# A change to a kernel

A Trainium2 kernel in raw Bass. Each change is traced through the code before it is run; then its result is given, and at the end why.

## The inputs

The reference program's inputs, by name, type and shape:

~~~text
L0_attn_x: float32 [4, 2048, 256]
L0_attn_Wq: float32 [256, 256]
L0_attn_Wk: float32 [256, 256]
L0_attn_Wv: float32 [256, 256]
L0_attn_Wb: float32 [16, 256]
L0_attn_Wo: float32 [256, 256]
L0_attn_conv_q: float32 [256, 4]
L0_attn_conv_k: float32 [256, 4]
L0_attn_conv_v: float32 [256, 4]
L0_attn_o_norm_w: float32 [16]
L0_ffn_gate_w: float32 [32, 256]
L0_ffn_gate_bias: float32 [32]
L0_ffn_expert_gate: float32 [32, 128, 256]
L0_ffn_expert_up: float32 [32, 128, 256]
L0_ffn_expert_down: float32 [32, 256, 128]
L0_ffn_shared_gate: float32 [256, 256]
L0_ffn_shared_up: float32 [256, 256]
L0_ffn_shared_down: float32 [256, 256]
L1_attn_A_log: float32 [16]
L1_attn_B: float32 [16, 256]
L1_attn_C: float32 [256, 16]
L1_attn_D: float32 [256]
L1_attn_W_delta: float32 [256, 256]
L1_attn_b_delta: float32 [256]
L1_ffn_weight: float32 [256, 256]
L1_ffn_bias: float32 [256]
~~~

## The kernel

This version passes the check below. Parts that the changes do not touch are left out, as marked.

~~~python
import concourse.bass as bass
from concourse import mybir
from contextlib import ExitStack
B, D, H, HD = 4, 256, 16, 16
P = 128
G = D // P
TB = 128
CH = 32
NC = TB // CH
N = B * TB
KC = 4
HIST = KC - 1
E, EG, TOPG, TOPK, SCALING = 32, 4, 2, 8, 2.5
EI = 128
SHARED = 2
NS = 16
# ... lines 17 to 23 stand in the diff
TAKEN = -3.0e38
LOG_EXP = "natural_log_exp_and_others"
TILE_BANKS = {"T": (3,), "GU": (4, 5, 6), "YT": (7,)}
ALONE_BANKS = {"T": (3, 0), "GU": (4, 5, 6, 1), "YT": (7, 2)}
LAG, LEAD = 3, 3
EARLY = 16
class Ring:
    def __init__(self, full, empty):
        self.full, self.empty = full, empty
        self.used, self.place, self.turn = [0] * len(full), {}, {}
    def take(self, name, i, banks):
        turn = self.turn.get(banks, 0)
        bank = banks[turn % len(banks)]
        self.turn[banks] = turn + 1
        self.place[name, i] = bank, self.used[bank]
        self.used[bank] += 1
        return self.place[name, i]
    def filled(self, engine, name, i):
        bank, use = self.place[name, i]
        engine.wait_ge(self.full[bank], use + 1)
        return bank
    def emptied(self, engine, name, i):
        bank, use = self.place[name, i]
        engine.wait_ge(self.empty[bank], use + 1)
class Steps:
    def __init__(self, sem):
        self.sem, self.n = sem, 0
    def did(self, instruction):
        instruction.then_inc(self.sem, 1)
        self.n += 1
    def wait(self, engine, back=0):
        engine.wait_ge(self.sem, self.n - back)
class Share:
    def __init__(self, run, per, of):
        self.run, self.per, self.of, self.at, self.done = run, per, of, 0, 0
    def __call__(self, weight):
        self.at += weight
        want = self.at * self.per // self.of
        self.run(want - self.done)
        self.done = want
def stages(j, NB):
    on = {s: j + ahead for s, ahead in (("A", 2), ("B", 1), ("C", 0), ("P", -1)) if 0 <= j + ahead < NB}
    if "P" in on and on["P"] + 1 in (NB * 11 // 16, NB):
        on["H"] = int(on["P"] + 1 == NB)
    return on
def network_kernel(nc, x, wproj, wo, wdelta, wb_state, wgate, wc_state, wshared, wexp, wquant, sel,
                   ident, heads, mean, drow, brow, gbrow, convw, onorm, alog, bdelta, lower, out):
    T = x.shape[1]
    NB = T // TB
    HALVES = 2
    FIRST = NB * 11 // 16
    NR = 3
    CAP = B * FIRST * TB + TILE
    NTH = [B * TB * blocks * TOPK // TILE + E - 1 for blocks in (FIRST, NB - FIRST)]
    NT = sum(NTH)
    NQ = -(-max(NTH) // P)
    NY = 6
    SPARE = NY * TILE
    ROWS = E * CAP + E * TILE
    xs = [nc.dram_tensor(f"scr_xs{h}", [ROWS, ROW], F32, kind="Internal").ap() for h in range(HALVES)]
    ys = [nc.dram_tensor(f"scr_ys{h}", [SPARE + blocks * B * TB * TOPK, D], F32, kind="Internal").ap()
          for h, blocks in enumerate((FIRST, NB - FIRST))]
    x1s = nc.dram_tensor("scr_x1", [NB, P, NC * D], F32, kind="Internal").ap()
    with ExitStack() as ctx:
        first = ctx.enter_context(ExitStack())
        def sb(name, shape, dt=F32):
            return ctx.enter_context(nc.sbuf_tensor(name, shape, dt))
        def sb1(name, shape, dt=F32):
            return first.enter_context(nc.sbuf_tensor(name, shape, dt))
        def sem(name):
            return ctx.enter_context(nc.semaphore(name))
        identity = sb("identity", [P, P])
        w_quant = sb("w_quant", [P, G, D])
        one_col = sb("one_col", [P, 1])
        zero_col = sb("zero_col", [P, 1])
        eps_col = sb("eps_col", [P, 1])
        eps5_col = sb("eps5_col", [P, 1])
        least_col = sb("least_col", [P, 1])
        less_col = sb("less_col", [P, 1])
        a_neg = sb("a_neg", [P, 1])
        a_log = sb("a_log", [P, 1])
        idx = sb("idx", [P, NR, NC, TOPK], I32)
        row_ids = sb("row_ids", [P, NC, TOPK])
# ... lines 107 to 124 left out
        zeros = sb("zeros", [P, 2 * ROW])
# ... lines 126 to 164 left out
        before = sb1("before", [P, P])
# ... lines 166 to 187 left out
        xn_r = sb1("xn_r", [P, NR, NC, ROW])
        silu_s = sq_o[:, 0:N]
        oh1 = tu[:, 1].rearrange("p i k -> p (i k)").rearrange("p (c k e) -> p c k e", c=NC, k=TOPK)
        first.close()
        NX, NW, NX3, NH, NRT = 6, 7, 4, 5, 18
        SL = (NTH[1] + LAG - 30) // (FIRST - 2)
        xt = sb("xt", [P, NX, 2, ROW])
# ... lines 195 to 199 left out
        hit = sb("hit", [P, 4, TOPK])
        hit_of = sb("hit_of", [P, 4, 2, TOPK])
# ... lines 202 to 208 left out
        yg = sb("yg", [P, NG, TOPK + 1, D])
# ... lines 210 to 287 left out
        s_xt = [sem(f"s_xt{n}") for n in range(NX)]
# ... lines 289 to 311 left out
        SENT = NC * TOPK
# ... lines 313 to 322 left out
        def _(pe):
# ... lines 324 to 435 left out
            def route_turn(p, g):
                pe.wait_ge(s_xn["route"], p + 1)
                turn_rows("RT", p, xn_r[:, p % NR, :, 0:D], g)
# ... lines 439 to 575 left out
            def turn_tile(t):
                pe.wait_ge(s_xt[t % NX], 16 * (t // NX + 1))
                bank = into("T", t)
                for k in range(G):
                    for r in range(2):
                        last = pe.transpose(ps[:, bank, k * TILE + r * P:k * TILE + (r + 1) * P],
                                            xt[:, t % NX, r, k * P:(k + 1) * P], identity[:])
# ... lines 583 to 756 left out
        def _(sp):
# ... lines 758 to 805 left out
            def load_tile(t):
                h, n = (0, t) if t < NTH[0] else (1, t - NTH[0])
                at = sp.value_load(tab[n // P:n // P + 1, h, n % P:n % P + 1], min_val=0, max_val=ROWS - TILE)
                if t >= NX:
                    ring.filled(sp, "T", t - NX)
                    sp.wait_ge(s_route, (t - NX) // 2 + 1)
                sp.dma_start(xt[:, t % NX].rearrange("p r d -> p (r d)"),
                             xs[h][bass.ds(at, TILE), :].rearrange("(p r) d -> p (r d)", r=2))\
                    .then_inc(s_xt[t % NX], 16)
# ... lines 815 to 837 left out
            def load_rows(n):
# ... lines 839 to 849 left out
                at = SPARE + (n - h * NC * FIRST) * P * TOPK
                sp.dma_start(yg[:, n % NG, 0:TOPK, :].rearrange("p k d -> p (k d)"),
                             ys[h][at:at + P * TOPK, :].rearrange("(p k) d -> p (k d)", k=TOPK))\
                    .then_inc(s_yg[n % NG], 16)
                sp.dma_start(yg[:, n % NG, TOPK, :], x1s[i][:, c * D:(c + 1) * D]).then_inc(s_yg[n % NG], 16)
# ... lines 855 to 858 left out
            slots(NTH[0] + 9 + NX)
# ... lines 860 to 883 left out
        def _(pool):
            def send_rows(i, c, k):
                if c == 0 and k == 0:
                    pool.wait_ge(s_idx, i + 1)
                sent = (NC * i + c) * TOPK + k
# ... lines 889 to 891 left out
                nc.gpsimd.indirect_dma_start(
                    xs[int(i >= FIRST)][:, :], bass.IndirectOffsetOnAxis(idx[:, i % NR, c, k:k + 1], 0),
                    xn_r[:, i % NR, c, :], None).then_inc(s_scat[sent % 2], 16)
# ... lines 895 to 904 left out
            EVERY = NTH[0] // (BESIDE * NC * TOPK)
            for i in range(NB - BESIDE):
                for c in range(NC):
                    for k in range(TOPK):
                        send_rows(i, c, k)
            for t in range(NT):
                store_tile(t)
                n = t // EVERY
                if t % EVERY == EVERY - 1 and n < BESIDE * NC * TOPK:
                    send_rows(NB - BESIDE + n // (NC * TOPK), n // TOPK % NC, n % TOPK)
        @block.scalar
        def _(act):
# ... lines 917 to 932 left out
            def route_rows(p):
                if p >= NR:
                    scattered(act, SENT * (p - NR + 1))
                rows("route", p, xn_r[:, p % NR, :, 0:D], x_res[:, p % 2])
# ... lines 937 to 1227 left out
                if i == FIRST - 2:
                    slots(NT)
                if i:
                    store(i - 1)
            quant_turns(NB - 1)
            store(NB - 1)
        @block.vector
        def _(dve):
            V = nc.vector
            sA, sB, sP, sT, s3, sQ, sI = (Steps(s) for s in (s_dA, s_dB, s_dP, s_dT, s_d3, s_dq, s_init))
            sR = Steps(s_dR)
            def norm_stats(src, ph, st):
                for c in range(NC):
                    st.did(V.bn_stats(stats[ph][:, c, :], src[:, c, :]))
                st.wait(dve)
                for c in range(NC):
                    V.bn_aggr(mv[ph][:, c, :], stats[ph][:, c, :]).then_inc(s_var[ph], 1)
            def offsets(ph, i):
                dve.wait_ge(s_std[ph], i + 1)
                V.scalar_tensor_tensor(off[ph][:], mv[ph][:, :, 0], -1.0, std[ph][:], ALU.mult, ALU.mult)\
                    .then_inc(s_off[ph], 1)
            def normalize(dst, src, ph, i, st):
                dve.wait_ge(s_std[ph], i + 1)
                for c in range(NC):
                    last = V.tensor_scalar(dst[:, c, :], src[:, c, :], mv[ph][:, c, 0:1],
                                           std[ph][:, c:c + 1], ALU.subtract, ALU.mult)
                    if c < NC - 1:
                        st.did(last)
                return last
            def quantize(qa, qb, qc, n, st, between=None):
                def blk(t):
                    return t.rearrange("p (n q) -> p n q", q=QB)
                def per_block(k):
                    return qs[:, 0:n, k:k + 1].broadcast_to([P, n, QB])
                st.did(V.tensor_scalar(qb.bitcast(I32), qa.bitcast(I32), 0x7FFFFFFF, None, ALU.bitwise_and))
                st.wait(dve)
                st.did(V.tensor_reduce(qs[:, 0:n, 0], blk(qb), AX.X, ALU.max))
                st.wait(dve)
                if between:
                    between(1)
                st.did(V.tensor_scalar(qs[:, 0:n, 1], qs[:, 0:n, 0], 1.0 / 7.5, 1e-30, ALU.mult, ALU.max))
                st.wait(dve)
                st.did(V.reciprocal(qs[:, 0:n, 2], qs[:, 0:n, 1]))
                st.wait(dve)
                st.did(V.tensor_tensor(blk(qb), blk(qa), per_block(2), ALU.mult))
                st.wait(dve)
                if between:
                    between(1)
                st.did(V.tensor_scalar(qc.bitcast(I32), qb.bitcast(I32), 0x7F800000, None, ALU.bitwise_and))
                st.wait(dve)
                st.did(V.tensor_scalar(qc, qc, 1.0, STEP_MAGIC, ALU.max, ALU.mult))
                st.wait(dve)
                if between:
                    between(1)
                st.did(V.tensor_tensor(qa, qb, qc, ALU.add))
                st.wait(dve)
                st.did(V.tensor_tensor(qa, qa, qc, ALU.subtract))
                st.wait(dve)
                if between:
                    between(1)
                st.did(V.tensor_tensor(qb, qa, qb, ALU.subtract))
                st.wait(dve)
                st.did(V.scalar_tensor_tensor(qb, qb, 16 * STEP_MAGIC, qc, ALU.mult, ALU.is_equal))
                st.wait(dve)
                if between:
                    between(1)
                st.did(V.tensor_tensor(qb, qb, qc, ALU.mult))
                st.wait(dve)
                st.did(V.scalar_tensor_tensor(qa, qb, -1.0 / (8 * STEP_MAGIC), qa, ALU.mult, ALU.add))
                st.wait(dve)
                if between:
                    between(1)
                return V.tensor_tensor(blk(qa), blk(qa), per_block(1), ALU.mult)
            V.memset(zeros[:], 0.0).then_inc(s_init, 1)
            sI.n = 1
            sI.did(V.memset(raw[:, :, :, TB:TB + HIST], 0.0))
            sI.did(V.memset(eps_col[:], 1e-6))
            sI.did(V.memset(eps5_col[:], 1e-5))
            sI.did(V.memset(one_col[:], 1.0))
            sI.did(V.memset(zero_col[:], 0.0))
# ... lines 1308 to 1313 stand in the diff
            dve.wait_ge(s_const, ALL_CONST)
            dve.wait_ge(s_aneg, 1)
            sI.wait(dve)
            sI.did(V.tensor_scalar(a_neg[:], a_neg[:], -1.0, None, ALU.mult))
            for g in range(G):
                sI.did(V.tensor_scalar(w_o[:, g, :], w_o[:, g, :], o_norm[:], None, ALU.mult))
            sI.did(V.tensor_reduce(eye[:], identity[:].rearrange("p (q t) -> p t q", t=CH), AX.X, ALU.add))
            sI.did(V.tensor_reduce(s_mask[:], ones_head[:].rearrange("p (q t) -> p t q", t=2 * HD), AX.X, ALU.add))
            sI.did(V.tensor_tensor_scan(upto[:], ones_all[:], identity[:], zero_col[:], ALU.mult, ALU.add))
            sI.did(V.memset(caps[:], float(CAP)))
            sI.wait(dve)
            sI.did(V.tensor_tensor_scan(m_incl[:], ones_all[:, 0:CH], eye[:], zero_col[:], ALU.mult, ALU.add))
            sI.did(V.tensor_copy(par[:], s_mask[:].rearrange("p (e m) -> p e m", e=2)[:, :, 0]))
            sI.did(V.tensor_tensor(before[:], upto[:], identity[:], ALU.subtract))
            sI.did(V.tensor_reduce(tile_no[:, 0:1], upto[:], AX.X, ALU.add))
            sI.did(V.tensor_tensor_scan(ecap1[:], ones_all[:, 0:E], caps[:], zero_col[:], ALU.mult, ALU.add))
            sI.wait(dve)
            sI.did(V.tensor_tensor(m_strict[:], m_incl[:], eye[:], ALU.subtract))
            sI.did(V.tensor_scalar(tile_no[:, 0:1], tile_no[:, 0:1], -1.0, float(P), ALU.mult, ALU.add))
            sI.did(V.tensor_scalar(ecap1[:], ecap1[:], 1.0 - CAP, None, ALU.add))
            sI.wait(dve)
            for n in range(1, NQ):
                sI.did(V.tensor_scalar(tile_no[:, n:n + 1], tile_no[:, 0:1], float(n * P), None, ALU.add))
            sI.did(V.tensor_scalar(id_base[:], tile_no[:, 0:1], float(TOPK), float(SPARE - 1), ALU.mult, ALU.add))
            for c in range(NC):
                sI.did(V.tensor_tensor_scan(row_ids[:, c, :], ones_all[:, 0:TOPK], ones_all[:, 0:TOPK], zero_col[:],
                                            ALU.mult, ALU.add))
            for r in range(2):
                for n in range(NY):
                    sI.did(V.tensor_scalar(spare[:, n, r:r + 1], tile_no[:, 0:1], 2.0, float(n * TILE + r),
                                           ALU.mult, ALU.add))
                sI.did(V.tensor_scalar(in_tile[:, r:r + 1], tile_no[:, 0:1], 2.0, float(r + 1), ALU.mult, ALU.add))
            sI.wait(dve)
            for c in range(NC):
                sI.did(V.tensor_scalar(row_ids[:, c, :], row_ids[:, c, :], float(c * P * TOPK), None, ALU.add))
            sI.wait(dve)
            flat_ids = row_ids[:].rearrange("p c k -> p (c k)")
            sI.did(V.tensor_tensor(flat_ids, flat_ids, id_base[:].broadcast_to([P, NC * TOPK]), ALU.add))
            sI.wait(dve)
            dve.sem_inc(s_ready, 1)
            def pre_means(i):
                dve.wait_ge(s_x, 64 * (i + 1))
                norm_stats(x_in, "pre", sA)
            def pre_rows(i):
                offsets("pre", i)
            def tap(i, n, k):
                if k == 0:
                    ring.emptied(dve, f"PROJ{n}", i)
                else:
                    tapped[n]()
                dst = conv[:, n, :].rearrange("p (b t) -> p b t", b=B)
                last = V.scalar_tensor_tensor(dst, raw[:, n, :, k:k + TB], conv_w[:, n // G, n % G, k:k + 1], dst,
                                              ALU.mult, ALU.add)
                if k < HIST - 1:
                    sA.did(last)
                    at = sA.n
                    tapped[n] = lambda: dve.wait_ge(s_dA, at)
                else:
                    last.then_inc(s_conv, 1)
            tapped = {}
            def taps(i, *ns):
                for k in range(HIST):
                    for n in ns:
                        tap(i, n, k)
            def query_rows(i):
                dve.wait_ge(s_norm, 2 * (i + 1))
                if i >= 2:
                    dve.wait_ge(s_r, NC * (i - 1))
                sA.did(V.scalar_tensor_tensor(nq[:, i % 2, 1], conv[:, 0:G, :], HD ** -0.5, sq[:, 0:G, :],
                                              ALU.mult, ALU.mult))
            def key_rows(i):
                dve.wait_ge(s_silu, 6 * i + 4)
                V.tensor_tensor(conv[:, G:2 * G, :], conv[:, G:2 * G, :], sq[:, G:2 * G, :], ALU.mult)\
                    .then_inc(s_kn, 1)
                ring.emptied(dve, "PROJ6", i)
                ring.emptied(dve, "PROJ7", i)
                dve.wait_ge(s_kn, i + 1)
                V.scalar_tensor_tensor(nq[:, i % 2, 0], conv[:, G:2 * G, :], -1.0, beta[:], ALU.mult, ALU.mult)\
                    .then_inc(s_nq, 1)
            def new_inputs(i):
# ... lines 1394 to 1539 left out
            def positions(p):
# ... lines 1541 to 1549 left out
                for c in range(NC):
                    st.did(V.max(xn_r[:, p % NR, c, D:D + TOPK], posv[:, c, :]))
            def weights(p):
                st = sP
                pos8, ids, w8 = (xn_r[:, p % NR, :, D + n * TOPK:D + (n + 1) * TOPK] for n in range(3))
                first_id = float((p - (FIRST if p >= FIRST else 0)) * NC * P * TOPK)
                st.wait(dve)
                st.did(V.tensor_scalar(ids, row_ids[:], first_id, None, ALU.add))
                st.did(V.tensor_tensor(oh1, posv[:].unsqueeze(2).broadcast_to([P, NC, TOPK, E]),
                                       pos8.unsqueeze(3).broadcast_to([P, NC, TOPK, E]), ALU.is_equal))
                st.wait(dve)
                st.did(V.tensor_tensor(oh1, oh1, gw[:].unsqueeze(2).broadcast_to([P, NC, TOPK, E]), ALU.mult))
# ... lines 1562 to 1633 left out
                if Ps:
                    head_norm(p)
                if A:
                    pre_means(a)
                if Bs:
                    key_tokens(b_)
                if j >= 2:
                    shared_rows(j - 2, 0)
                if Bs:
                    pair_tiles(b_, 1)
                if j >= 2:
                    shared_rows(j - 2, 1)
                if A:
                    pre_rows(a)
                if Bs:
                    value_tokens(b_)
                if Ps:
                    residual(p)
                if Bs:
                    pair_tiles(b_, 2)
                if C:
                    new_state(j, 0)
                if Ps:
                    route_rows(p)
                    if p:
                        weights(p - 1)
                if Bs:
                    pair_tiles(b_, 3)
                    solve_diagonal()
                    solve(1, 7)
                    solve(7, 11)
                if C:
                    right_side(j, 1)
                if Bs:
                    solve(11, 14)
                if A:
                    taps(a, 2, 3)
                if Bs:
                    solve(14, 16)
                if C:
                    new_state(j, 1)
                if Bs:
                    solve(16, 19)
                if Ps:
                    gated(p, 0)
                if A:
                    taps(a, 0, 1)
                if Bs:
                    solve(19, 22)
                if C:
                    right_side(j, 2)
                if Bs:
                    solve(22, 26)
                if Ps:
                    gated(p, 1)
                if A:
                    taps(a, 4, 5)
                if C:
                    new_state(j, 2)
                if Ps:
                    choose(p)
                if C:
                    right_side(j, 3)
                if Bs:
                    solve(26, 31)
                    solve_back(b_)
                if Ps:
                    positions(p)
                if A:
                    query_rows(a)
                if C:
                    new_state(j, 3)
                if A:
                    key_rows(a)
                    new_inputs(a)
                if "H" in on:
                    tables(on["H"])
            def route_tiles(t):
                st = sR
                for n in (t, t + 1):
# ... lines 1714 to 1720 stand in the diff
                st.wait(dve)
                st.did(V.tensor_tensor(hit_of[:], said[:, :, 1:3, :], hit[:].unsqueeze(2)
                                       .broadcast_to([P, 4, 2, TOPK]), ALU.mult))
                st.wait(dve)
                rows = of_row[:, t % NRT:t % NRT + 2].rearrange("p t r w -> p (t r) w")
                st.did(V.tensor_reduce(rows, hit_of[:], AX.X, ALU.add))
                st.wait(dve)
                V.tensor_tensor(idx_t[:, t % NRT:t % NRT + 2].rearrange("p t r -> p (t r)"), rows[:, :, 0],
                                spare[:, t % NY:t % NY + 2].rearrange("p n r -> p (n r)"), ALU.max)\
                    .then_inc(s_route, 1)
            def tile_step(t):
                dve.wait_ge(s_2s, t + 1)
                bank = ring.place["GU", t][0]
                if t >= NH:
                    ring.filled(dve, "YT", t - NH)
                V.tensor_tensor(h2[:, t % NH, :], sg2[:, t % NH, :], ps[:, bank, TILE:2 * TILE], ALU.mult)\
                    .then_inc(s_xe[bank], 1)
            def slots(n):
                for _ in range(n):
                    t = next(tiles, None)
                    if t is None:
                        return
                    if t < NT:
                        tile_step(t)
                    if t % 2 == 0 and t + 2 < NT:
                        route_tiles(t + 2)
            p = NB - 1
            tiles = iter(range(NT + LAG))
            shared_rows(p - 1, 0)
            shared_rows(p - 1, 1)
            route_tiles(0)
            head_sums(p)
            head_norm(p)
            slots(2)
            residual(p)
            route_rows(p)
            weights(p - 1)
            slots(4)
            gated(p, 0)
            gated(p, 1)
            choose(p)
            slots(4)
            positions(p)
            weights(p)
            shared_rows(p, 0)
            shared_rows(p, 1)
            slots(4)
            tables(1)
            slots(2)
            sP.did(V.memset(h_last[:], 0.0))
            for p in range(NB):
                if p == NB - 1:
                    dve.wait_ge(s_later, ALL_LATER)
                    V.tensor_tensor(d_diag[:], d_diag[:], identity[:].unsqueeze(1).broadcast_to([P, G, P]), ALU.mult)\
                        .then_inc(s_skip, 1)
                    quantize(qa0, qb0, qc0, G * D // QB, sQ, slots).then_inc(s_wqr, 1)
                slots((NTH[0] - EARLY) // NB)
            slots((NTH[0] - EARLY) % NB - 6)
            def combine(i, c):
                n = NC * i + c
                dve.wait_ge(s_yg[n % NG], 32 * (n // NG + 1))
                if c == 0 and i >= NX3:
                    dve.wait_ge(s_store[i % 2], 64 * ((i - NX3) // 2 + 1))
                rows = yg[:, n % NG].rearrange("p k d -> p (k d)")
                k = TOPK
                while k > 2:
                    k //= 2
                    s3.did(V.tensor_tensor(rows[:, 0:k * D], rows[:, 0:k * D], rows[:, k * D:2 * k * D], ALU.add))
                    s3.wait(dve)
                row = x3[:, i % NX3, c, :]
                s3.did(V.tensor_tensor(row, rows[:, 0:D], rows[:, D:2 * D], ALU.add))
                s3.wait(dve)
                V.tensor_tensor(row, row, rows[:, TOPK * D:], ALU.add).then_inc(s_comb, 1)
            def combine_between(i, c, run=slots):
                combine(i, c)
                run(2)
            def tail_means(i):
                dve.wait_ge(s_comb, NC * (i + 1))
                norm_stats(x3[:, i % NX3], "tail", s3)
            def tail_rows(i):
# ... lines 1801 to 1927 left out
~~~

## The check

Each version is built for the chip and then run in the instruction-level simulator with its race detector on. The run must end, and the outputs must be finite and agree with the reference within bounds. A version can fail by a data race, a semaphore race, a deadlock, NaN or inf, wrong values, a read of memory that it has not written, or a refusal by the build. The simulator fills memory that was never written with NaN and refuses most reads of bytes that still belong to an earlier tile. The race detector takes semaphore waits and drains, with what follows from them, as order. Queue order serves between TensorE's matmuls and transposes, except in the row-tile case below; on another engine it does not order a compute instruction's write after an earlier compute instruction's read, whatever the distance. It also counts as data races, when nothing orders them, two engines on one PSUM bank and 32-partition quadrant, reads included; two matmuls from different row tiles of one tiling mode into one bank and quadrant; and two Pool instructions in which different Q7 cores both read or both write the same 16 partitions, the cores being counted from each operand's start partition. A wait on an engine's compute instruction covers its earlier compute instructions. Most reads of SBUF or PSUM bytes last written under another tensor's name are refused, padding included.

## Change 1, to the kernel above

~~~diff
--- before.py
+++ after.py
@@ -17,7 +17,7 @@
 QB = 32
 TILE = 256
 EW = 2 * G * EI + D
-ROW = D + 3 * TOPK
+ROW = 320
 F32, I32 = mybir.dt.float32, mybir.dt.int32
 ALU, ACT, AX = mybir.AluOpType, mybir.ActivationFunctionType, mybir.AxisListType
 STEP_MAGIC = 1.5 * 2.0 ** 20
@@ -1308,6 +1308,7 @@
             sI.did(V.memset(ones_all[:], 1.0))
             sI.did(V.memset(least_col[:], 1e-12))
             sI.did(V.memset(less_col[:], -1e-12))
+            sI.did(V.memset(xn_r[:, :, :, D + 3 * TOPK:], 0.0))
             sI.did(V.memset(macc[:], 0.0))
             sI.did(V.memset(tab_f[:], 0.0))
             V.memset(s_sb[:], 0.0).then_inc(s_sev, 1)
@@ -1714,7 +1715,7 @@
                     dve.wait_ge(s_xt[n % NX], 16 * (n // NX + 1))
                     if n >= NRT:
                         dve.wait_ge(s_ys[n % NY], 32 * ((n - NRT) // NY + 1))
-                said = xt[:, t % NX:t % NX + 2, :, D:ROW].rearrange("p t r (w k) -> p (t r) w k", w=3)
+                said = xt[:, t % NX:t % NX + 2, :, D:D + 3 * TOPK].rearrange("p t r (w k) -> p (t r) w k", w=3)
                 here = place[:, t:t + 2].rearrange("p t r -> p (t r)")
                 st.did(V.tensor_tensor(hit[:], said[:, :, 0, :], here.unsqueeze(2).broadcast_to([P, 4, TOPK]),
                                        ALU.is_equal))
~~~

### Trace

1. Hunks in order.
 - `ROW` goes from 256 + 24 = 280 to 320. It sizes `xs`, `zeros`, `xn_r` and `xt`.
 - A Vector `memset` of `xn_r[:, :, :, 280:]` is added, counted on `s_init`.
 - `said` is now cut at `D + 3 * TOPK` = 280, where it was cut at `ROW`.

2. Row bytes go from 1120 to 1280.
 - `zeros` goes from 2240 to 2560 (+320).
 - `xn_r` is 3*4*ROW*4, from 13440 to 15360 (+1920).
 - `xt` is 6*2*ROW*4, the same sizes (+1920).
 - `xn_r` comes from `sb1`, and `first.close()` precedes `xt`, so the two growths belong to different phases. The peak grows by at most 2240 bytes if the freed space is reused.
 - The other allocations are left out, so the total against the roughly 208 KiB usable cannot be formed. Space stays a risk.

3. Is the memset legal? The operand is [128, 3, 4, 40] fp32 in SBUF with steps 1280, 320 and 1. It starts at byte 1120 of a row, a multiple of 4. Partitions come from dim 0 alone and the output is contiguous in the last dim. It closes as legal.

4. Who writes the padding before its first read? `indirect_dma_start` sends `xn_r[:, i % NR, c, :]`, now 320 columns.
 - Columns 0:256 come from `route_rows`. Columns 256:280 come from `positions` (`V.max` into `D:D + TOPK`) and `weights` (`ids` at 264, `w8` at 272).
 - Columns 280:320 come only from the new memset, which covers all three slots and four c. No printed later write touches them, so block 3 in slot 0 sends the same zeros.
 - The name is `xn_r` in writer and reader.

5. Is that memset ordered before the Pool DMA? At c = k = 0 Pool runs `pool.wait_ge(s_idx, i + 1)`. The producer of `s_idx` is left out.
 - The memset is in Vector's init. After it come `sI.wait(dve)` on the full count and `sem_inc(s_ready, 1)`.
 - `weights` and `positions` run after that wait and feed the row being sent. Any semaphore covering those Vector writes covers the memset, because a wait on an engine's compute instruction covers its earlier compute instructions.
 - Other writers of `xn_r` use disjoint columns. This closes.

6. Does the extra `s_init` count break a fixed wait? `sI.did` raises both the semaphore and `sI.n`, so `sI.wait(dve)` stays exact. The addition sits after `raw`, the eps columns, `one_col`, `zero_col` and `less_col`, so a literal wait on those keeps its number. Only `macc`, `tab_f` and later ones move by one, and no printed wait names them by a literal.

7. The round trip through DRAM. `xs` has width `ROW`. `load_tile` at t = 0 moves 256 rows as `(p r) d -> p (r d)`, which is 640 elements per partition, and `xt[:, 0]` is 2*320 = 640. The shapes match.
 - Rows past an expert's count depend on `zeros`, width `2 * ROW` = 640, two rows per partition. The fill itself is left out, but its buffer scales with the row.
 - One run of 2560 bytes per partition is far below the descriptor limit.

8. The readers of `xt`. `turn_tile` reads `k * P:(k + 1) * P`, at most column 255. `said` at t = 0 takes slots 0:2, r 0:2, columns 256:280, split as w = 3, k = 8. Steps are 640 for t and 320 for r, so `(t r)` merges into 4 rows of step 320. At t = 4 the slots are 4:6, and at t = 6 they are 0:2 again. `hit` [P, 4, 8] and `hit_of` [P, 4, 2, 8] still fit. Left at `ROW`, 64 columns would not divide by 3; the third hunk answers that.

9. Are indices still exact? They count rows, not bytes. `CAP`, `ROWS` and `row_ids` do not contain `ROW`, and `IndirectOffsetOnAxis` on axis 0 takes the new row step from `xs`. The printed `value_load` bounds are in rows as well. This closes.

10. Reuse after `first.close()`. The tail of `xt` and everything allocated after it sit 1920 bytes further on from the freed base, if the allocator is a stack. `xn_r` keeps its start and ends 1920 later.
 - A tensor formerly just past `xn_r` stays just past it. One formerly just before it could now reach into it.
 - Pool still sends the last `BESIDE` blocks between `store_tile` calls, so such an early tensor would race. `yg` is loaded late, since the printed `slots(NTH[0] + 9 + NX)` runs past the tiles beside which those blocks are sent.
 - The `sb1` list, the tensors between `xt` and `yg`, and the first load's waits are left out. This stays open without evidence of a fault.

11. Weighing. Padding, counts, shapes and indices all close. What remains is unseen: the SBUF total and the shifted overlays, as a refusal or a race. The riskiest new access is the scatter reading columns 280:320, closed by `V.memset(xn_r[:, :, :, D + 3 * TOPK:], 0.0)`. The forecast is a pass, with moderate confidence.

Verdict before the run: it passes the check (chance of passing: 60 in 100).

### Result

The version passed the check. It also gave the right result on a Trainium2 chip.

## Why change 1 passed

A near version read memory that it had not written, or went out of bounds:

~~~text
RuntimeError: Attempt to read data for sbuf tensor xn_r (id: 103) accessed memory that's partially uninitialized
~~~

From that version to this one:

~~~diff
--- before.py
+++ after.py
@@ -1309,4 +1309,5 @@
             sI.did(V.memset(least_col[:], 1e-12))
             sI.did(V.memset(less_col[:], -1e-12))
+            sI.did(V.memset(xn_r[:, :, :, D + 3 * TOPK:], 0.0))
             sI.did(V.memset(macc[:], 0.0))
             sI.did(V.memset(tab_f[:], 0.0))
~~~

The change widens a row to `ROW = 320`, while the kernel still writes only columns 0:280 of `xn_r`: `route_rows` fills 0:D, and `positions` and `weights` fill `D + n * TOPK` for n = 0, 1, 2. The scatter sends whole rows, `xn_r[:, i % NR, c, :]`, so it also reads columns 280:320.

The only printed writer of those 40 columns is `sI.did(V.memset(xn_r[:, :, :, D + 3 * TOPK:], 0.0))`, which covers all three slots and all four c. It runs once, and no printed line writes the padding again, so later uses of a slot send the same zeros. `sI.wait(dve)` follows it before the Vector engine reaches the routing work.

The near version differs by that one line. Its message, "Attempt to read data for sbuf tensor xn_r", "partially uninitialized", does not name the reading instruction; the scatter is the likely one. The rule comes from the check: a version can fail by a read of memory that it has not written, padding included. Before the change `ROW = D + 3 * TOPK` protected the same scatter, because the row had no padding. On the reading side, `said` now ends at `D + 3 * TOPK`, so its 24 columns still split by w = 3.

The trace in hindsight. The forecast was right. Step 4 decided it: it names columns 280:320 as written only by the new memset and read by the scatter. The near version's message fits this: it reports a read of partly unwritten `xn_r`, though it names neither the columns nor the reader. Step 5 rested in part on the left-out producer of `s_idx`, and step 7 on the left-out fill from `zeros`. Steps 2 and 10 could not form the SBUF total or the overlay after `first.close()`. The accepted build settles the space doubt, and the race detector reported nothing on the shifted overlays. The right result on the chip agrees for that run.

To carry over. When a row constant grows past the columns that are filled, find every whole-row reader, such as a scatter taking `:` in the last dim, and check that something writes the new columns in every slot, under that name, before the first read. Check too that any slice ending at the constant still splits as its `rearrange` requires.
